# A change to a kernel

A Trainium2 kernel in raw Bass. Each change is traced through the code before it is run; then its result is given, and at the end why.

## The inputs

From the reference program:

~~~python
kernel_name = 'mk_vit_tower_cls_d4_tok_img768_r4_22caa5'
~~~

The reference program's inputs, by name, type and shape:

~~~text
x: float32 [64, 3, 84, 84]
cls_tok: float32 [1, 1, 192]
L0_tok_conv_w: float32 [192, 3, 16, 16]
L0_tok_conv_b: float32 [192]
L0_tok_pos_table: float32 [1024, 192]
L0_attn_qA: float32 [192, 48]
L0_attn_qB: float32 [48, 192]
L0_attn_kA: float32 [192, 48]
L0_attn_kB: float32 [48, 192]
L0_attn_vA: float32 [192, 48]
L0_attn_vB: float32 [48, 192]
L0_attn_o_w: float32 [192, 192]
L0_ffn_gate_w: float32 [192, 32]
L0_ffn_gate_b: float32 [32]
L0_ffn_w1: float32 [32, 192, 768]
L0_ffn_b1: float32 [32, 768]
L0_ffn_w2: float32 [32, 768, 192]
L0_ffn_b2: float32 [32, 192]
L1_attn_qkv_w: float32 [2304, 192]
L1_attn_proj_w: float32 [192, 768]
L1_attn_proj_b: float32 [192]
L1_attn_tab_kv: float32 [30, 64]
L1_attn_tab_kh: float32 [30, 64]
L1_attn_tab_vv: float32 [30, 64]
L1_attn_tab_vh: float32 [30, 64]
L1_ffn_Wg: float32 [192, 8]
L1_ffn_W1: float32 [8, 192, 768]
L1_ffn_b1: float32 [8, 768]
L1_ffn_W2: float32 [8, 768, 192]
L1_ffn_b2: float32 [8, 192]
L2_attn_qkv_w: float32 [576, 192]
L2_attn_proj_w: float32 [192, 192]
L2_attn_proj_b: float32 [192]
L2_attn_rand_matrix: float32 [12, 16, 32]
L2_ffn_ln1_g: float32 [192]
L2_ffn_ln1_b: float32 [192]
L2_ffn_in_w: float32 [576, 192]
L2_ffn_in_b: float32 [576]
L2_ffn_out_w: float32 [192, 192]
L2_ffn_out_b: float32 [192]
L2_ffn_mlp_w1: float32 [192, 768]
L2_ffn_mlp_b1: float32 [768]
L2_ffn_mlp_w2: float32 [768, 192]
L2_ffn_mlp_b2: float32 [192]
L2_ffn_ln2_g: float32 [192]
L2_ffn_ln2_b: float32 [192]
L2_ffn_gate_w: float32 [4, 192]
L2_ffn_gate_b: float32 [4]
L2_ffn_exp_w1: float32 [4, 192, 768]
L2_ffn_exp_b1: float32 [4, 768]
L2_ffn_exp_w2: float32 [4, 768, 192]
L2_ffn_exp_b2: float32 [4, 192]
L3_attn_Wq: float32 [192, 192]
L3_attn_bq: float32 [192]
L3_attn_Wk: float32 [192, 192]
L3_attn_bk: float32 [192]
L3_attn_Wv: float32 [192, 192]
L3_attn_bv: float32 [192]
L3_attn_Wo: float32 [192, 192]
L3_attn_bo: float32 [192]
L3_ffn_g1: float32 [192]
L3_ffn_b1: float32 [192]
L3_ffn_g2: float32 [192]
L3_ffn_b2: float32 [192]
L3_ffn_Wr: float32 [192]
L3_ffn_br: float32 []
L3_ffn_Wq: float32 [192, 192]
L3_ffn_bq: float32 [192]
L3_ffn_Wk: float32 [192, 192]
L3_ffn_bk: float32 [192]
L3_ffn_Wv: float32 [192, 192]
L3_ffn_bv: float32 [192]
L3_ffn_Wo: float32 [192, 192]
L3_ffn_bo: float32 [192]
L3_ffn_Wm: float32 [192, 192]
L3_ffn_bm: float32 [192]
L3_ffn_W1: float32 [192, 768]
L3_ffn_bf1: float32 [768]
L3_ffn_W2: float32 [768, 192]
L3_ffn_bf2: float32 [192]
~~~

## The kernel

This version passes the check below. Parts that the changes do not touch are left out, as marked.

~~~python
import numpy as np
import concourse.bass as bass
from concourse import mybir
from contextlib import ExitStack
F32 = mybir.dt.float32
F32R = mybir.dt.float32r
I32 = mybir.dt.int32
ALU = mybir.AluOpType
ACT = mybir.ActivationFunctionType
AX = mybir.AxisListType
D = 192
DA = 128
DB = D - DA
IMG, SLOT = 64, 26
SIDE = 5
TOK = IMG * SLOT
TILES = TOK // 128
HID = 768
HC = HID // 128
PIX = 768
BLOCKS = [(0, 3), (3, 3), (6, 3), (9, 4)]
RAW = 2 * HID + HC * D
# ... lines 23 to 28 left out
        self.sem, self.at = sem, at
class Attention:
    def __init__(self, dram, kind, H, d, G, qk, qcol, vcol, C, dve_steps, scale=1.0, bias=None, vb=None, ob=None,
# ... lines 32 to 34 left out
        self.scale, self.bias, self.vb, self.ob, self.no = scale, bias, vb, ob, no
        self.no_q = 4 if kind == "performer" else NC
        self.R, self.NC, self.HCH, self.low_rank, self.mix = R, NC, H // NC, low_rank, mix
class Columns:
# ... lines 39 to 43 left out
    def __getitem__(self, name):
        a, w = self.at[name]
        return slice(a, a + w)
    def lo(self, name):
        return self.at[name][0]
SHAPE_COLS = Columns([("ident", 128), ("head16", 6), ("head32", 3), ("head64", 2), ("cos", SLOT), ("sin", SLOT),
                      ("causal", SLOT), ("halfnorm", D), ("relv", 50), ("relh", 50), ("order8", 8)])
DATA_COLS = Columns([("L0_b1", 32 * HC), ("L1_b1", 8 * HC), ("L2m_b1", HC), ("L2e_b1", 4 * HC), ("L3_b1", HC),
                     ("L2f_qb", 2), ("L2f_kb", 2), ("L3a_qb", 2), ("L3a_kb", 2), ("L3f_qb", 2), ("L3f_kb", 2),
                     ("L1_ob", 2), ("L2a_ob", 2), ("L2f_ob", 2), ("L3a_ob", 2), ("L3f_ob", 2),
                     ("ln_L2f1", 4), ("ln_L2f2", 4), ("ln_L3f1", 4), ("ln_L3f2", 4),
# ... lines 55 to 57 left out
ROW_COLS = Columns([("ones", 128), ("L0_gb", 32), ("L1_gb", 8), ("L2_gb", 4),
                    ("L3_br", 2), ("L2f_vb", D), ("L3a_vb", D), ("L3f_vb", D), ("L2m_b2", D), ("L3_b2", D),
                    ("L3_bo", D), ("L3_bm", D)])
def vit_tower(nc, a, out, stop=99):
    ctx = ExitStack()
    def sb(name, shape, dt=F32, scope=None):
        return (scope or ctx).enter_context(nc.sbuf_tensor(name, shape, dt))
# ... lines 65 to 70 left out
    with ctx:
        h_tok = sb("h_tok", [128, TILES, D])
        y_tok = sb("y_tok", [128, TILES, D])
        n_tok = sb("n_tok", [128, TILES, D])
        feat = sb("feat", [128, 2, TOK])
        XP = TOK + 8
        xa_hi = sb("xa_hi", [128, XP], F32R)
        xa_lo = sb("xa_lo", [128, XP], F32R)
        xb = sb("xb", [128, XP], F32R)
        shp = sb("shp", [128, SHAPE_COLS.n])
        dat = sb("dat", [128, DATA_COLS.n])
        row = sb("row", [1, ROW_COLS.n])
        gate = sb("gate", [128, TILES, 32])
        gate_t = feat[0:32, 1, :]
        gsc = feat[:, 0, :].rearrange("p (k n) -> p k n", k=4)
        stats = sb("stats", [128, TILES, 6])
        mv = sb("mv", [128, TILES, 2])
        rstd = sb("rstd", [128, 4, TILES])
        sml = sb("sml", [128, 160])
        gw_hi = sb("gw_hi", [128, 2, 32], F32R)
        gw_lo = sb("gw_lo", [128, 2, 32], F32R)
        ex = ExitStack()
        raw = [sb(f"raw{j}", [128, RAW], scope=ex) for j in range(2)]
        w1_hi = [sb(f"w1_hi{j}", [128, 2, HID], F32R, ex) for j in range(2)]
        w1_lo = [sb(f"w1_lo{j}", [128, 2, HID], F32R, ex) for j in range(2)]
        w2 = [sb(f"w2_{j}", [128, HC, 2 * D], F32R, ex) for j in range(2)]
# ... lines 97 to 102 stand in the diff
        conv_w = sb("conv_w", [128, PIX // 128, D], scope=cv)
        tok0 = sb("tok0", [128, TILES, D], scope=cv)
        conv_row = sb("conv_row", [1, TOK + D], scope=cv)
        cv.close()
        AW, NARROW = 5760, 2304
        nr = ExitStack()
        sb("wp_narrow", [128, NARROW], F32R, nr)
        spare = sb("spare", [128, AW - NARROW], scope=nr)
        nr.close()
        at = ExitStack()
        wp_hi = sb("wp_hi", [128, AW], F32R, at)
        wp_lo = sb("wp_lo", [128, AW], F32R, at)
        xs = sb("xs", [128, 3, 512], F32R, at)
        o_hi = sb("o_hi", [128, 6 * 208], F32R, at)
        o_lo = sb("o_lo", [128, 6 * 208], F32R, at)
# ... lines 118 to 136 left out
        bank = [pb(f"bank{j}") for j in range(8)]
        pix_in = [ctx.enter_context(nc.semaphore(f"pix_in{c}")) for c in range(PIX // 128)]
        names = ["consts_in", "conv_in", "phase_done", "dve_step", "act_step", "pool_step",
                 "w_in0", "w_in1", "w_split", "h_full", "h_act", "h_split", "y_full", "y_used", "att_in",
# ... lines 141 to 160 left out
        def beside(phase, *others):
# ... lines 162 to 166 left out
            all_of = (phase,) + others
# ... lines 168 to 174 left out
        def conv_phase():
            b = base(job_full=TILES, job_used=TILES)
            def tensor(pe):
                pe.wait_ge(s["conv_in"].sem, 32)
                PC = PIX // 128
                def product(t, c):
                    nc.tensor.matmul(bank[t % 8][:, 0:D], pix[:, c, 128 * t:128 * t + 128], conv_w[:, c, :],
                                     start=c == 0, stop=False)
                def bias(t):
                    nc.tensor.matmul(bank[t % 8][:, 0:D], conv_row[0:1, 128 * t:128 * t + 128],
# ... lines 185 to 190 left out
                for t in range(8):
                    bias(t)
                for t in range(8, TILES):
# ... lines 194 to 196 left out
                    bias(t)
            def vector(dve):
                dve.wait_ge(s["consts_in"].sem, 16 * CONSTS)
                for t in range(TILES):
                    dve.wait_ge(s["job_full"].sem, b["job_full"] + t + 1)
                    nc.vector.tensor_tensor(h_tok[:, t, :], bank[t % 8][:, 0:D], tok0[:, t, :],
                                            ALU.add).then_inc(s["job_used"].sem, 1)
            phases.append(dict(tensor=tensor, vector=vector))
        def norm_phase(src, dst, *others):
            b = base(dve_step=2 * TILES + 2, act_step=1, scale_full=1)
            ON_DVE = 7
            def vector(dve):
                for t in range(TILES):
                    nc.vector.bn_stats(stats[:, t, :], src[:, t, :]).then_inc(s["dve_step"].sem, 1)
# ... lines 211 to 220 left out
                                               ALU.mult).then_inc(s["scale_full"].sem, 1)
                for t in range(ON_DVE):
                    nc.vector.tensor_scalar(dst[:, t, :], src[:, t, :], mv[:, t, 0:1], rstd[:, 2, t:t + 1],
                                            ALU.subtract, ALU.mult)
            def scalar(act):
                preload(ACT.Sqrt)
                act.wait_ge(s["dve_step"].sem, b["dve_step"] + 2 * TILES + 1)
                nc.scalar.activation(rstd[:, 1, :], rstd[:, 0, :], ACT.Sqrt).then_inc(s["act_step"].sem, 1)
                act.wait_ge(s["scale_full"].sem, b["scale_full"] + 1)
                for t in range(ON_DVE, TILES):
                    nc.scalar.activation(dst[:, t, :], src[:, t, :], ACT.Identity, bias=rstd[:, 3, t:t + 1],
                                         scale=rstd[:, 2, t:t + 1])
            phases.append(beside(dict(vector=vector, scalar=scalar), *others))
        def transpose_b(o, x):
            ident = shp[:, SHAPE_COLS["ident"]]
# ... lines 236 to 242 stand in the diff
                return bank[2 * i][:, 0:128 * n], bank[2 * i + 1][:, 0:128 * n]
            def tensor(pe):
                for i, (t0, n) in enumerate(TBLK):
                    if norm_of is not None:
                        pe.wait_ge(s["normed"].sem, b["normed"] + i + 1)
                    pa, pbk = banks(i, n)
                    for j in range(n):
                        y = src[:, t0 + j, :]
                        nc.tensor.transpose(pa[:, 128 * j:128 * j + 128], y[:, 0:DA], ident)
                        ins = transpose_b(pbk[:, 128 * j:128 * j + 128], y)
                    ins.then_inc(s["t_full"].sem, 1)
            def scalar(act):
                def root(i):
                    t0, n = TBLK[i]
# ... lines 257 to 259 left out
                def normalise(i):
                    t0, n = TBLK[i]
                    act.wait_ge(s["scale_full"].sem, b["scale_full"] + i + 1)
                    for t in range(t0, t0 + n):
                        ins = nc.scalar.activation(src[:, t, :], norm_of[:, t, :], ACT.Identity,
                                                   bias=rstd[:, 3, t:t + 1], scale=rstd[:, 2, t:t + 1])
                    ins.then_inc(s["normed"].sem, 1)
                def high(i):
                    t0, n = TBLK[i]
                    act.wait_ge(s["t_full"].sem, b["t_full"] + i + 1)
                    for part in range(2):
                        src_p = banks(i, n)[part]
                        c = slice(128 * t0, 128 * (t0 + n))
                        for o in ((feat[:, part, c],) if ln else ((xa_hi, xb)[part][:, c],)):
                            if ln:
                                g = DATA_COLS.lo(ln) + part
                                ins = nc.scalar.activation(o, src_p, ACT.Identity, bias=dat[:, g + 2:g + 3],
# ... lines 277 to 282 stand in the diff
                    root(0)
                    root(1)
                    normalise(0)
                    root(2)
                    normalise(1)
                    root(3)
                    high(0)
                    normalise(2)
                    normalise(3)
                else:
                    high(0)
                for i in range(1, 4):
                    high(i)
            def vector(dve):
                def statistics(i):
                    t0, n = TBLK[i]
                    first = b["dve_step"] + 2 * t0 + i
                    for t in range(t0, t0 + n):
                        nc.vector.bn_stats(stats[:, t, :], norm_of[:, t, :]).then_inc(s["dve_step"].sem, 1)
# ... lines 302 to 316 left out
                if norm_of is not None:
# ... lines 318 to 325 left out
                for i, (t0, n) in enumerate(TBLK):
                    dve.wait_ge(s["hi_full"].sem, b["hi_full"] + i + 1)
                    c = slice(128 * t0, 128 * (t0 + n))
                    pa, pbk = banks(i, n)
                    va, vb = (feat[:, 0, c], feat[64:128, 1, c]) if ln else (pa, pbk[64:128, :])
                    if ln:
                        nc.vector.tensor_copy(xa_hi[:, c], feat[:, 0, c]).then_inc(s["hi_step"].sem, 1)
                        nc.vector.tensor_copy(xb[:, c], feat[:, 1, c]).then_inc(s["hi_step"].sem, 1)
                        dve.wait_ge(s["hi_step"].sem, b["hi_step"] + 2 * i + 2)
                    nc.vector.tensor_tensor(xa_lo[:, c], va, xa_hi[:, c].bitcast(F32), ALU.subtract)
                    nc.vector.tensor_tensor(xb[64:128, c], vb, xb[64:128, c].bitcast(F32), ALU.subtract)\
                        .then_inc(s["lo_full"].sem, 1)
            if norm_of is None:
                for name in ("dve_step", "root", "normed", "scale_full", "t_used"):
                    signals[name].at = b[name]
            phases.append(beside(dict(tensor=tensor, scalar=scalar, vector=vector), *others))
        def five(o, wh, wl, xh, xl, xbt, w_first, start=True, stop=True):
            parts = [(wh[0], xh), (wh[0], xl), (wl[0], xh), (wh[1], xbt), (wl[1], xbt)]
            for n, (w, x) in enumerate(parts):
                l, r = (w, x) if w_first else (x, w)
                ins = nc.tensor.matmul(o, l, r, start=start and n == 0, stop=stop and n == 4)
            return ins
        def gates(E, g_col, gb_col, kind):
# ... lines 349 to 354 left out
            def logits(pe):
                pe.wait_ge(s["dve_step"].sem, b["dve_step"] + 2)
                NJ = TOK // 4
                for j in range(4):
                    c = slice(NJ * j, NJ * (j + 1))
                    five(bank[j][0:E, 0:NJ], [gw_hi[:, 0, 0:E], gw_hi[:, 1, 0:E]],
                         [gw_lo[:, 0, 0:E], gw_lo[:, 1, 0:E]], xa_hi[:, c], xa_lo[:, c], xb[:, c], True)\
                        .then_inc(s["job_full"].sem, 1)
                pe.wait_ge(s["job_used"].sem, b["job_used"] + 4)
                for t in range(TILES):
                    o = bank[0][:, E * t:E * t + E]
                    ins = nc.tensor.matmul(o, gate_t[0:E, 128 * t:128 * t + 128],
                                           shp[0:E, SHAPE_COLS.lo("ident"):SHAPE_COLS.lo("ident") + E],
# ... lines 368 to 372 left out
            def turn(pe):
                pe.wait_ge(s["job_full"].sem, b["job_full"] + 6)
                for t in range(TILES):
                    if t >= 3:
                        pe.wait_ge(s["t_used"].sem, b["t_used"] + t - 2)
                    nc.tensor.transpose(bank[1 + t % 3][0:E, 0:128], gate[:, t, 0:E],
                                        shp[:, SHAPE_COLS["ident"]]).then_inc(s["t_full"].sem, 1)
                pe.wait_ge(s["t_used"].sem, b["t_used"] + TILES)
            def exponents(act):
                NJ = TOK // 4
                for j in range(4):
                    act.wait_ge(s["job_full"].sem, b["job_full"] + j + 1)
                    nc.scalar.activation(gate_t[0:E, NJ * j:NJ * (j + 1)], bank[j][0:E, 0:NJ], ACT.Identity)\
# ... lines 386 to 391 left out
            def keep_turned(act):
                for t in range(TILES):
                    act.wait_ge(s["t_full"].sem, b["t_full"] + t + 1)
                    nc.scalar.activation(gate_t[0:E, 128 * t:128 * t + 128], bank[1 + t % 3][0:E, 0:128],
                                         ACT.Identity).then_inc(s["t_used"].sem, 1)
            def vector(dve):
                n = [b["dve_step"]]
                link = chain(dve, s["dve_step"], n)
                w = dat[:, DATA_COLS[g_col]].rearrange("p (k e) -> p k e", k=2)
# ... lines 401 to 403 left out
                lg = bank[0][:, 0:TILES * E].rearrange("p (t e) -> p t e", e=E)
# ... lines 405 to 458 left out
        def split_weights(pool, b, e, j, i, before_low=None):
# ... lines 460 to 463 left out
            r2 = raw[j][:, 2 * HID:RAW].rearrange("p (c n) -> p c n", c=HC)
            nc.gpsimd.tensor_copy(w1_hi[j][:, :, :], r1).then_inc(s["w_split"].sem, 1)
# ... lines 466 to 469 left out
            nc.gpsimd.tensor_tensor(w1_lo[j][:, :, :], r1, w1_hi[j][:, :, :].bitcast(F32),
# ... lines 471 to 474 left out
        def experts_phase(E, dram, b1_col, b2_col, res, func, weights, gating=None):
            b = base(h_full=24 * E, h_act=24 * E, h_split=24 * E, y_full=TILES * (E + 1),
# ... lines 477 to 508 left out
            def tensor(pe):
                if gating:
                    gating["tensor"][0](pe)
                def second_biases():
                    if gating:
                        gating["tensor"][1](pe)
                    for t in range(TILES):
                        if t >= 4:
                            pe.wait_ge(s["y_used"].sem, b["y_used"] + t - 3)
                        if E == 1:
                            l, r = row[0:1, ROW_COLS["ones"]], row[0:1, ROW_COLS[b2_col]]
                        else:
                            l, r = gate_t[0:E, 128 * t:128 * t + 128], dat[0:E, DATA_COLS[b2_col]]
                        nc.tensor.matmul(bank[t % 4][:, 0:D], l, r, start=True, stop=True)\
                            .then_inc(s["y_full"].sem, 1)
# ... lines 524 to 537 stand in the diff
                        n = TILES * (e + 1) + t0 + t
                        if t == 0:
                            pe.wait_ge(s["h_split"].sem, b["h_split"] + 24 * e + 6 * k + 6)
                        pe.wait_ge(s["y_used"].sem, b["y_used"] + n - (3 if t0 + t else 0))
                        o = bank[(t0 + t) % 4]
                        c = slice(128 * t, 128 * t + 128)
                        for m in range(HC):
                            nc.tensor.matmul(o[:, 0:2 * D], hid_hi[k % 2][:, m, c], w2[j][:, m, :],
                                             start=m == 0, stop=False)
                            ins = nc.tensor.matmul(o[:, 0:D], hid_lo[k % 2][:, m, c], w2[j][:, m, 0:D],
                                                   start=False, stop=m == HC - 1)
                        ins.then_inc(s["y_full"].sem, 1)
                def body(e, j, i):
                    pe.wait_ge(s["w_split"].sem, b["w_split"] + 4 * (e + 1))
                    up(e, j, 0)
# ... lines 553 to 559 left out
            def scalar(act):
# ... lines 561 to 563 left out
                def body(e, j, i):
                    for k, (t0, nt) in enumerate(BLOCKS):
                        for m in range(HC):
                            n = 24 * e + 6 * k + m
                            act.wait_ge(s["h_full"].sem, b["h_full"] + n + 1)
                            act.wait_ge(s["h_split"].sem, b["h_split"] + n - 2)
                            col = DATA_COLS.lo(b1_col) + m
                            hold(act)
                            bias = dat[:, col:col + 1] if E == 1 else dat[:, bass.ds(HC * e + col, 1)]
                            nc.scalar.activation(hid[(6 * k + m) % 3][:, 0:128 * nt],
                                                 bank[4 + (6 * k + m) % 4][:, 0:128 * nt], func,
                                                 bias=bias).then_inc(s["h_act"].sem, 1)
# ... lines 576 to 578 left out
            def vector(dve):
                if gating:
                    gating["vector"](dve)
                def add_second_biases():
                    for t in range(TILES):
                        dve.wait_ge(s["y_full"].sem, b["y_full"] + t + 1)
                        nc.vector.tensor_tensor(res[:, t, :], bank[t % 4][:, 0:D], res[:, t, :],
                                                ALU.add).then_inc(s["y_used"].sem, 1)
                def split(e, j, k):
                    t0, nt = BLOCKS[k]
                    w = 128 * nt
# ... lines 590 to 593 left out
                    for m in range(HC):
                        n = 24 * e + 6 * k + m
                        dve.wait_ge(s["h_act"].sem, b["h_act"] + n + 1)
# ... lines 597 to 603 left out
                def gather(e, j, k):
                    t0, nt = BLOCKS[k]
                    for t in range(t0, t0 + nt):
                        n = TILES * (e + 1) + t
                        dve.wait_ge(s["y_full"].sem, b["y_full"] + n + 1)
                        o = bank[t % 4]
# ... lines 610 to 616 left out
                def body(e, j, i):
                    split(e, j, 0)
                    if is_first(e):
                        add_second_biases()
                    for k in range(1, 4):
                        split(e, j, k)
# ... lines 623 to 626 left out
        def add_back_phase(res, *others):
            b = base(t_full=TILES, t_used=TILES)
            ident = shp[:, SHAPE_COLS["ident"]]
            def tensor(pe):
                for t in range(TILES):
                    if t >= 8:
                        pe.wait_ge(s["t_used"].sem, b["t_used"] + t - 7)
                    c = slice(128 * t, 128 * t + 128)
                    nc.tensor.transpose(bank[t % 8][:, 0:128], feat[:, 0, c], ident)
                    nc.tensor.transpose(bank[t % 8][:, 64:192], feat[:, 1, c], ident)\
                        .then_inc(s["t_full"].sem, 1)
            def vector(dve):
                for t in range(TILES):
                    dve.wait_ge(s["t_full"].sem, b["t_full"] + t + 1)
                    nc.vector.tensor_tensor(res[:, t, :], bank[t % 8][:, 0:D], res[:, t, :],
                                            ALU.add).then_inc(s["t_used"].sem, 1)
            phases.append(beside(dict(tensor=tensor, vector=vector), *others))
        def quantise_phase(x):
            b = base(dve_step=10, t_full=1, job_full=1)
            v = x[:, :, :].rearrange("p t d -> p (t d)")
            q = y_tok[:, :, :].rearrange("p t d -> p (t d)")
            top, one, sc, inv = (sml[:, 150 + j:151 + j] for j in range(4))
            def tensor(pe):
                pe.wait_ge(s["dve_step"].sem, b["dve_step"] + 1)
                nc.tensor.transpose(bank[0][0:1, 0:128], top, shp[:, SHAPE_COLS["ident"]])\
                    .then_inc(s["t_full"].sem, 1)
                pe.wait_ge(s["dve_step"].sem, b["dve_step"] + 4)
                nc.tensor.matmul(bank[1][:, 0:1], row[0:1, ROW_COLS["ones"]], one[0:1, :], start=True, stop=True)\
                    .then_inc(s["job_full"].sem, 1)
            def vector(dve):
# ... lines 657 to 659 left out
                link(nc.vector.tensor_reduce(one[0:1, :], bank[0][0:1, 0:128], AX.X, ALU.max))
# ... lines 661 to 663 left out
                link(nc.vector.tensor_copy(sc, bank[1][:, 0:1]))
# ... lines 665 to 672 left out
        def route_phase():
# ... lines 674 to 678 left out
            NJ = TOK // 4
# ... lines 680 to 698 left out
            def tensor(pe):
                pe.wait_ge(s["dve_step"].sem, b["dve_step"] + 2)
                for j in range(4):
                    c = slice(NJ * j, NJ * (j + 1))
                    five(bank[j][0:2, 0:NJ], [gw_hi[:, 0, 0:2], gw_hi[:, 1, 0:2]],
                         [gw_lo[:, 0, 0:2], gw_lo[:, 1, 0:2]], xa_hi[:, c], xa_lo[:, c], xb[:, c], True)\
                        .then_inc(s["job_full"].sem, 1)
                pe.wait_ge(s["bridge"].sem, b["bridge"] + 112)
                for x in range(12):
                    r, j = BROADCAST[x]
                    pe.wait_ge(s["job_used"].sem, b["job_used"] + (4 if x < 4 else x + 1))
                    src = (w_row, s_row, m_row)[r]
                    nc.tensor.matmul(bank[4 + x % 4][:, 0:NJ], row[0:1, ROW_COLS["ones"]],
                                     src[:, NJ * j:NJ * (j + 1)], start=True, stop=True).then_inc(s["job_full"].sem, 1)
            def scalar(act):
                for j in range(4):
                    act.wait_ge(s["job_full"].sem, b["job_full"] + j + 1)
                    nc.scalar.activation(s_row[:, NJ * j:NJ * (j + 1)], bank[j][0:1, 0:NJ], ACT.Sigmoid,
                                         bias=row[0:1, ROW_COLS.lo("L3_br"):ROW_COLS.lo("L3_br") + 1])\
                        .then_inc(s["job_used"].sem, 1)
            def vector(dve):
                link = chain(dve, s["dve_step"], [b["dve_step"]])
                w = dat[:, DATA_COLS["L3_r"]].rearrange("p (k e) -> p k e", k=2)
# ... lines 722 to 740 left out
                for x in range(12):
                    r, j = BROADCAST[x]
                    dve.wait_ge(s["job_full"].sem, b["job_full"] + 4 + x + 1)
                    p = bank[4 + x % 4][:, 0:NJ]
                    c = slice(NJ * j, NJ * (j + 1))
                    mc = slice(NJ // SLOT * j, NJ // SLOT * (j + 1))
                    if r == 0:
                        nc.vector.tensor_tensor(o_f[:, 0:NJ], feat[:, 0, c], p, ALU.mult)
                        link(nc.vector.tensor_tensor(o_f[:, NJ:2 * NJ], feat[:, 1, c], p, ALU.mult))
                        nc.vector.tensor_reduce(pool[:, :, mc], o_f[:, 0:2 * NJ].rearrange(
# ... lines 751 to 753 left out
                    elif r == 1:
                        for k in range(2):
                            t = nc.vector.tensor_tensor(
                                o_f[:, NJ * k:NJ * (k + 1)].rearrange("p (m t) -> p m t", t=SLOT),
                                p.rearrange("p (m t) -> p m t", t=SLOT),
                                pool[:, k, mc].unsqueeze(2).to_broadcast(g3), ALU.mult)
                        t.then_inc(s["job_used"].sem, 1)
                        dve.wait_ge(s["job_used"].sem, b["job_used"] + 4 + x + 1)
                        link(nc.vector.tensor_tensor(feat[:, :, c], feat[:, :, c], o_f[:, 0:2 * NJ].rearrange(
                            "p (c n) -> p c n", c=2), ALU.add))
                    else:
# ... lines 765 to 768 left out
                        link(nc.vector.tensor_tensor(feat[:, :, c], feat[:, :, c],
# ... lines 770 to 775 left out
        mask_b = n_tok[:, :, :].rearrange("p t d -> p (t d)")[:, 0:TOK]
        ROUTE = [0]
        def add_phase(dst, src):
            def vector(dve):
                nc.vector.tensor_tensor(dst[:, :, :], dst[:, :, :], src[:, :, :], ALU.add)
            phases.append(dict(vector=vector))
        def attention_weights(cfg, after):
# ... lines 783 to 797 left out
            def tensor(pe):
# ... lines 799 to 802 left out
                for m in range(5):
                    f = (0, 0, 1, 1, 2)[m]
                    for k in range(2):
# ... lines 806 to 808 left out
                        nc.tensor.matmul(bank[n % 4][:, 0:D], low[:, 256 * f + 128 * k:256 * f + 128 * k + 128],
                                         low[:, 768 + D * m:768 + D * m + D], start=True, stop=True)\
                            .then_inc(s["job_full"].sem, 1)
            def scalar(act):
                for m in range(5 if low_rank else 0):
                    for k in range(2):
# ... lines 815 to 817 left out
                        nc.scalar.activation(wp_raw[:, c:c + D], bank[n % 4][:, 0:D], ACT.Identity)\
# ... lines 819 to 822 left out
                nc.scalar.activation(wp_hi[:, 0:cols], wp_raw[:, 0:cols], ACT.Identity)\
# ... lines 824 to 833 left out
        def attention_phase(cfg):
# ... lines 835 to 859 left out
            dve_order += [("+shift", 0), ("+shift", 1), "split"]
# ... lines 861 to 909 left out
            def qcols(c):
                return slice(c * QW, c * QW + n)
            def wo(w, k, c0):
                return w[:, 2 * cfg.C + k * D + c0:2 * cfg.C + k * D + c0 + 128]
            def bank_of(x):
                return bank[6 + x % 2]
# ... lines 916 to 924 left out
            def gpsimd(pool):
                def stage(i):
                    for p, y in enumerate((xa_hi, xa_lo, xb)):
# ... lines 928 to 931 left out
                if rel_kind:
                    nc.gpsimd.memset(rel_table, 0.0).then_inc(s["rel_table"].sem, 1)
                    pool.wait_ge(s["rel_table"].sem, b["rel_table"] + 1)
                    for k in range(4):
                        nc.gpsimd.tensor_copy(rel_table[32 * k:32 * k + 20, 64 * k:64 * k + 64],
                                              dat[32 * k:32 * k + 20, DATA_COLS["tabv"]])\
# ... lines 938 to 949 left out
            def tensor(pe):
# ... lines 951 to 954 left out
                def scores(body, i, g):
# ... lines 956 to 961 left out
                    o = bank[4 + g % 2]
# ... lines 963 to 971 left out
                def rel_scores(body, g):
                    o = job(body, ("rel", g))
                    for im in range(4):
                        m = SLOT * (4 * g + im)
                        for c in range(NC):
                            ins = nc.tensor.matmul(o[32 * im:32 * im + 32, 40 * c:40 * c + 40],
                                                   q_t[0:R, c * QW + m:c * QW + m + 32],
                                                   dat[0:R, DATA_COLS["tabk"]], start=True, stop=True)
                    ins.then_inc(s["job_full"].sem, 1)
                def values(body, g):
# ... lines 982 to 994 left out
                    for v in range(halves):
                        pe.wait_ge(s["av_used"].sem, b["av_used"] + halves * t + v - 3)
                        hold(pe)
                        ob = bank[halves * g + v]
# ... lines 999 to 1027 left out
                def projections(body, ys):
                    m = bass.ds(n * (body.i + 1), n)
                    for y in ys:
# ... lines 1031 to 1033 left out
                        five(o[0:R, 0:n], w_pair(wp_hi, c0, R), w_pair(wp_lo, c0, R), xa_hi[:, m], xa_lo[:, m],
                             xb[:, m], True).then_inc(s["job_full"].sem, 1)
                def features(body, f):
                    first = 0 if f == "fq" else 2
                    pe.wait_ge(s["qk_ready"].sem, b["qk_ready"] + 2 * (body.i + 1) + (1 if f == "fk" else 2))
                    for c in range(4):
                        o = job(body, (f, c))[0:96, 0:n]
                        r0 = DATA_COLS.lo("rand") + D * (c // 2) + 96 * (c % 2)
                        h0 = SHAPE_COLS.lo("halfnorm") + 96 * (c % 2)
                        nc.tensor.matmul(o, dat[0:96, r0:r0 + 96], k_t[0:96, first + c // 2, 0:n],
# ... lines 1044 to 1047 left out
                def value_projections(body):
                    pe.wait_ge(s["staged"].sem, b["staged"] + 3 * (body.i + 2))
                    hold(pe)
                    for g in range(G):
                        for v in range(halves):
                            o = job(body, ("v", (g, v)))[:, 0:WH]
                            c0 = cfg.vcol + WH * v
                            gc = slice(128 * g, 128 * g + 128)
                            ins = five(o, w_pair(wp_hi, c0, WH), w_pair(wp_lo, c0, WH), xs[:, 0, gc],
# ... lines 1057 to 1061 left out
                def project_out(body):
                    pe.wait_ge(s["o_split"].sem, b["o_split"] + body.i + 1)
                    for k in range(2):
                        o = job(body, ("out", k))[:, 0:n]
                        c0 = 64 * k
                        if no == 2:
                            ins = five(o, [wo(wp_hi, 0, c0), wo(wp_hi, 1, c0)], [wo(wp_lo, 0, c0), wo(wp_lo, 1, c0)],
                                       o_hi[:, 0:n], o_lo[:, 0:n], o_hi[:, n:2 * n], True, stop=not cfg.mix)
                            if cfg.mix:
                                five(o, [wo(wp_hi, 2, c0), wo(wp_hi, 3, c0)], [wo(wp_lo, 2, c0), wo(wp_lo, 3, c0)],
                                     mixed[:, 0, :], mixed[:, 1, :], mixed[:, 2, :], True, start=False, stop=False)
                                for y, name in enumerate(("L3_bo", "L3_bm")):
                                    r0 = ROW_COLS.lo(name) + c0
                                    ins = nc.tensor.matmul(o, row[0:1, r0:r0 + 128], mask_b[0:1, bass.ds(n * body.i, n)],
                                                           start=False, stop=y == 1)
                        else:
                            for f in range(no):
                                fc = slice(n * f, n * f + n)
# ... lines 1080 to 1106 left out
            def scalar(act):
# ... lines 1108 to 1111 left out
                def projections(body, ys):
                    if cfg.kind != "performer":
                        act.wait_ge(s["k_done"].sem, b["k_done"] + body.i + 1)
                    for y in ys:
                        kind, c = qk[y]
                        p = job(body, ("qk", y))[0:R, 0:n]
                        if cfg.kind == "performer":
                            ins = nc.scalar.activation(k_t[0:R, y, 0:n], p, ACT.Identity,
                                                       scale=float(cfg.d) ** -0.25)
# ... lines 1121 to 1124 left out
                        if cfg.bias:
                            col = DATA_COLS.lo(cfg.bias + {"q": "_qb", "k": "_kb"}[kind]) + c
                            ins = nc.scalar.activation(dst, p, ACT.Identity, bias=dat[0:R, col:col + 1])
                        else:
                            ins = nc.scalar.activation(dst, p, ACT.Identity)
# ... lines 1130 to 1143 left out
                def value_projections(body):
                    for g in range(G):
                        for v in range(halves):
                            nc.scalar.activation(v_t[:, g * W + WH * v:g * W + WH * v + WH],
                                                 job(body, ("v", (g, v)))[:, 0:WH], ACT.Identity)\
                                .then_inc(s["job_used"].sem, 1)
                def rel_scores(body, g):
                    nc.scalar.activation(rel[g][:, :, :].rearrange("p h r -> p (h r)"),
                                         job(body, ("rel", g))[:, 0:240], ACT.Identity)\
                        .then_inc(s["job_used"].sem, 1)
                def exponents(i, g):
# ... lines 1155 to 1157 left out
                    nc.scalar.activation(p_t[g % 2][:, 0:H, 0:SLOT], z_t[g % 2][:, 0:H, :],
                                         ACT.Exp, scale=cfg.scale).then_inc(s["p_full"].sem, 1)
                def values(body, g):
                    t = G * body.i + g
                    if rel_kind:
                        nc.scalar.activation(rel_mass[g], job(body, ("mass", g))[:, 0:384], ACT.Identity)\
                            .then_inc(s["job_used"].sem, 1)
                    for v in range(halves):
                        act.wait_ge(s["av_full"].sem, b["av_full"] + halves * t + v + 1)
                        nc.scalar.activation(o_t[g % 2][:, v * WH:v * WH + WH], bank[halves * g + v][:, 0:WH],
                                             ACT.Identity).then_inc(s["av_used"].sem, 1)
                def turn(body, g):
                    if g == 0:
                        act.wait_ge(s["o_split"].sem, b["o_split"] + body.i)
                    for v in range(halves):
                        o = job(body, ("t", (g, v)))
                        m = no // halves
                        src = o[:, 0:128 * m].rearrange("p (c b s) -> p c b s", c=m, b=4)[:, :, :, 0:SLOT]
                        dst = o_f[:, 0:no * n].rearrange("p (c g b s) -> p c g b s", c=no, g=G, b=4)[
                            :, v * m:v * m + m, g, :, :]
                        nc.scalar.activation(dst, src, ACT.Identity).then_inc(s["job_used"].sem, 1)
                def project_out(body):
                    for k in range(2):
                        o = job(body, ("out", k))[:, 0:n]
                        hold(act)
                        dst = feat[:, k, bass.ds(n * body.i, n)]
                        if cfg.ob:
                            col = DATA_COLS.lo(cfg.ob) + k
                            ins = nc.scalar.activation(dst, o, ACT.Identity, bias=dat[:, col:col + 1])
                        else:
                            ins = nc.scalar.activation(dst, o, ACT.Identity)
# ... lines 1189 to 1212 left out
            def vector(dve):
# ... lines 1214 to 1239 left out
                def shift(body, i, g):
                    t = G * i + g
                    j = g % 2
                    sc = bank[4 + j][:, 0:H * SLOT].rearrange("p (h s) -> p h s", s=SLOT)
# ... lines 1244 to 1274 left out
                    src = sc
                    if cfg.kind == "causal":
# ... lines 1277 to 1279 left out
                        src = z
                    if cfg.kind == "rel":
# ... lines 1282 to 1293 left out
                        m0 = m12[:, 2, :].unsqueeze(2)
                        link(nc.vector.tensor_tensor(m0, rl[:, :, 0:1], rl[:, :, 10:11], ALU.add))
                        nc.vector.tensor_tensor(z[:, :, 0:1], sc[:, :, 0:1], m0, ALU.add)
# ... lines 1297 to 1301 left out
                        src = z
                    link(nc.vector.tensor_reduce(mx, src, AX.X, ALU.max))
                    nc.vector.tensor_tensor(z, src, bc(mx.unsqueeze(2), n3), ALU.subtract)\
# ... lines 1305 to 1344 left out
                def split_result(body):
                    i = body.i
                    dve.wait_ge(s["job_used"].sem, b["job_used"] + body.nth(("t", (G - 1, halves - 1))) + 1)
                    if cfg.mix:
# ... lines 1349 to 1352 left out
                        nc.vector.tensor_copy(mixed[:, 0, :], feat[:, 0, bass.ds(n * i, n)])
                        link(nc.vector.tensor_copy(mixed[:, 2, :], feat[:, 1, bass.ds(n * i, n)]))
                        nc.vector.tensor_tensor(mixed[:, 1, :], feat[:, 0, bass.ds(n * i, n)],
                                                mixed[:, 0, :].bitcast(F32), ALU.subtract)
                        nc.vector.tensor_tensor(mixed[64:128, 2, :], feat[64:128, 1, bass.ds(n * i, n)],
# ... lines 1358 to 1396 left out
        qk4 = [("q", 0), ("q", 1), ("k", 0), ("k", 1)]
        std = dict(H=12, d=16, G=4, qk=qk4, qcol=lambda x: 96 * x, vcol=2 * D, C=3 * D)
        l0 = Attention("L0_att", "causal", 6, 32, 4, [(k, c) for k in ("q", "qr", "k", "kr") for c in range(2)],
                    lambda x: 96 * x, 4 * D, 5 * D, 25, scale=32 ** -0.5, low_rank=True)
        l1 = Attention("L1_att", "rel", 12, 64, 2, [(k, c) for k in ("q", "k") for c in range(6)],
                    lambda x: 128 * x, 12 * 128, 18 * 128, 35, scale=0.125, ob="L1_ob", no=6, R=128, NC=6)
        l2a = Attention("L2_att", "performer", dve_steps=17, ob="L2a_ob", NC=4, **std)
        l2f = Attention("L2_fat", "softmax", dve_steps=17, scale=0.25, bias="L2f", vb="L2f_vb", ob="L2f_ob", **std)
        l3a = Attention("L3_att", "log2", dve_steps=41, bias="L3a", vb="L3a_vb", ob="L3a_ob", **std)
        l3f = Attention("L3_fat", "softmax", dve_steps=19, scale=0.25, bias="L3f", vb="L3f_vb", ob="L3f_ob", mix=True,
                     **std)
        def attention(cfg, res, *others):
            attention_phase(cfg)
            add_back_phase(res, *others)
        conv_phase()
# ... lines 1412 to 1424 stand in the diff
        attention(l2a, h_tok)
        norm_phase(h_tok, y_tok, attention_weights(l2f, len(phases)))
# ... lines 1427 to 1436 stand in the diff
        norm_phase(h_tok, n_tok, attention_weights(l3a, len(phases)))
        quantise_phase(n_tok)
        features_phase(n_tok)
        attention(l3a, h_tok)
        norm_phase(h_tok, y_tok)
        features_phase(n_tok, ln="ln_L3f1", norm_of=y_tok)
        ROUTE[0] = len(phases)
        route_phase()
# ... lines 1445 to 1451 stand in the diff
        loads = [(shp[:, :], a["shape_pack"]), (dat[:, :], a["data_pack"]), (row[:, :], a["row_pack"]),
                 (tok0[:, :, :], a["tok0"])]
        CONSTS = len(loads)
        started = [n for n in names if signals[n] and n not in
                   ("consts_in", "conv_in", "w_in0", "w_in1", "att_in", "out_done", "bridge", "phase_done", "holds")]
        def run(eng, kind):
            for n, ph in enumerate(phases):
                if kind in ph:
                    ph[kind](eng)
                if kind != "gpsimd":
                    eng.drain().then_inc(s["phase_done"].sem, 1)
                eng.wait_ge(s["phase_done"].sem, 3 * (n + 1))
        @block.sync
        def _(sp):
            for dst, src in ((conv_w[:, :, :], a["conv_w"]), (conv_row[:, :], a["conv_row"])):
                sp.dma_start(dst, src).then_inc(s["conv_in"].sem, 16)
            for c in range(PIX // 128):
                sp.dma_start(pix[:, c, :], a["pixels"][:, c, :]).then_inc(pix_in[c], 16)
            for dst, src in loads:
                sp.dma_start(dst, src).then_inc(s["consts_in"].sem, 16)
# ... lines 1472 to 1475 left out
            sp.dma_start(out, h_tok[:, :, :]).then_inc(s["out_done"].sem, 16)
# ... lines 1477 to 1497 left out
def shape_pack():
    o = np.zeros((128, SHAPE_COLS.n), np.float32)
    p = np.arange(128)
    o[p, SHAPE_COLS.lo("ident") + p] = 1
    for name, d, rows in (("head16", 16, 96), ("head32", 32, 96), ("head64", 64, 128)):
        r = np.arange(rows)
        o[r, SHAPE_COLS.lo(name) + r // d] = 1
# ... lines 1505 to 1529 left out
def expert_pack(w1, w2):
    E = w1.shape[0]
# ... lines 1532 to 1537 left out
    o[:, :, 2 * HID:] = w2.reshape(E, HC, 128, D).transpose(0, 2, 1, 3).reshape(E, 128, HC * D)
    return o
def chunked_bias(b):
    return b.reshape(-1, HC, 128).transpose(2, 0, 1).reshape(128, -1)
def layout(i):
    g = {k: np.asarray(v) for k, v in i.items()}
    f = np.float32
    dat = np.zeros((128, DATA_COLS.n), f)
    row = np.zeros((1, ROW_COLS.n), f)
    def col(name, v):
        dat[:v.shape[0], DATA_COLS[name]] = v
# ... lines 1549 to 1560 left out
    for name, gg, bb in (("ln_L2f1", g["L2_ffn_ln1_g"], g["L2_ffn_ln1_b"]), ("ln_L2f2", g["L2_ffn_ln2_g"], g["L2_ffn_ln2_b"]),
                         ("ln_L3f1", g["L3_ffn_g1"], g["L3_ffn_b1"]), ("ln_L3f2", g["L3_ffn_g2"], g["L3_ffn_b2"])):
# ... lines 1563 to 1594 left out
    row[0, ROW_COLS.lo("L3_br")] = g["L3_ffn_br"]
# ... lines 1596 to 1605 left out
    arrays = {
        "conv_row": np.concatenate([(np.arange(TOK) % SLOT != 0).astype(f), g["L0_tok_conv_b"]])[None],
        "shape_pack": shape_pack(), "data_pack": dat, "row_pack": row,
# ... lines 1609 to 1652 left out
~~~

## The check

Each version is built for the chip and then run in the instruction-level simulator with its race detector on. The run must end, and the outputs must be finite and agree with the reference within bounds. A version can fail by a data race, a semaphore race, a deadlock, NaN or inf, wrong values, a read of memory that it has not written, or a refusal by the build. The simulator fills memory that was never written with NaN and refuses most reads of bytes that still belong to an earlier tile. The race detector takes semaphore waits and drains, with what follows from them, as order. Queue order serves between TensorE's matmuls and transposes, except in the row-tile case below; on another engine it does not order a compute instruction's write after an earlier compute instruction's read, whatever the distance. It also counts as data races, when nothing orders them, two engines on one PSUM bank and 32-partition quadrant, reads included; two matmuls from different row tiles of one tiling mode into one bank and quadrant; and two Pool instructions in which different Q7 cores both read or both write the same 16 partitions, the cores being counted from each operand's start partition. A wait on an engine's compute instruction covers its earlier compute instructions. Most reads of SBUF or PSUM bytes last written under another tensor's name are refused, padding included.

## Change 1, to the kernel above

~~~diff
--- before.py
+++ after.py
@@ -97,6 +97,7 @@
         hid = [sb(f"hid{j}", [128, 512], scope=ex) for j in range(3)]
         hid_hi = [sb(f"hid_hi{j}", [128, HC, 512], F32R, ex) for j in range(2)]
         hid_lo = [sb(f"hid_lo{j}", [128, HC, 512], F32R, ex) for j in range(2)]
+        xc = sb("xc", [128, XP], F32R, ex)
         ex.close()
         cv = ExitStack()
         pix = sb("pix", [128, PIX // 128, TOK], scope=cv)
@@ -236,7 +237,7 @@
             nc.tensor.transpose(o, x[:, DB:D], ident)
             return nc.tensor.transpose(o[0:DB, :], x[:, DA:D], ident)
         TBLK = [(0, 2), (2, 4), (6, 4), (10, 3)]
-        def features_phase(src, *others, ln=None, norm_of=None):
+        def features_phase(src, *others, ln=None, norm_of=None, twin=False):
             b = base(t_full=4, t_used=4, dve_step=2 * TILES + 4, root=4, normed=4, hi_full=4, scale_full=4, lo_full=4, hi_step=8 if ln else 0)
             ident = shp[:, SHAPE_COLS["ident"]]
             def banks(i, n):
@@ -277,6 +278,9 @@
                                                            scale=dat[:, g:g + 1])
                             else:
                                 ins = nc.scalar.activation(o, src_p, ACT.Identity)
+                    if twin:
+                        x = feat[64:128, 1, c] if ln else src_p[64:128, :]
+                        ins = nc.scalar.activation(xc[64:128, c], x, ACT.Identity)
                     ins.then_inc(s["hi_full"].sem, 1)
                 if norm_of is not None:
                     preload(ACT.Sqrt)
@@ -524,14 +528,20 @@
                 def up(e, j, k):
                     t0, nt = BLOCKS[k]
                     c = slice(128 * t0, 128 * (t0 + nt))
-                    for m in range(HC):
-                        n = 24 * e + 6 * k + m
-                        pe.wait_ge(s["h_act"].sem, b["h_act"] + n - 3)
-                        o = bank[4 + (6 * k + m) % 4][:, 0:128 * nt]
-                        mc = slice(128 * m, 128 * m + 128)
-                        five(o, [w1_hi[j][:, 0, mc], w1_hi[j][:, 1, mc]],
-                             [w1_lo[j][:, 0, mc], w1_lo[j][:, 1, mc]],
-                             xa_hi[:, c], xa_lo[:, c], xb[:, c], True).then_inc(s["h_full"].sem, 1)
+                    for m0 in range(0, HC, 2):
+                        for m in (m0, m0 + 1):
+                            n = 24 * e + 6 * k + m
+                            pe.wait_ge(s["h_act"].sem, b["h_act"] + n - 3)
+                            o = bank[4 + (6 * k + m) % 4][:, 0:128 * nt]
+                            mc = slice(128 * m, 128 * m + 128)
+                            nc.tensor.matmul(o, w1_hi[j][:, 0, mc], xa_hi[:, c], start=True, stop=False)
+                            nc.tensor.matmul(o, w1_hi[j][:, 0, mc], xa_lo[:, c], start=False, stop=False)
+                            nc.tensor.matmul(o, w1_lo[j][:, 0, mc], xa_hi[:, c], start=False, stop=False)
+                            nc.tensor.matmul(o, w1_hi[j][:, 1, mc], xb[:, c], start=False, stop=False)
+                        for m, r, x in ((m0, slice(0, 64), xb), (m0 + 1, slice(64, 128), xc)):
+                            o = bank[4 + (6 * k + m) % 4][:, 0:128 * nt]
+                            nc.tensor.matmul(o, w1_lo[j][r, 1, 128 * m:128 * m + 128], x[r, c], start=False,
+                                             stop=True).then_inc(s["h_full"].sem, 1)
                 def down(e, j, k):
                     t0, nt = BLOCKS[k]
                     for t in range(nt):
@@ -1412,13 +1422,13 @@
         features_phase(n_tok, attention_weights(l0, 1), norm_of=h_tok)
         load, split, w = expert_weights(32, a["L0_exp"], len(phases) + 1)
         attention(l0, h_tok, load)
-        features_phase(n_tok, split, norm_of=h_tok)
+        features_phase(n_tok, split, norm_of=h_tok, twin=True)
         g = gates(32, "L0_g", "L0_gb", "softmax")
         experts_phase(32, a["L0_exp"], "L0_b1", "L0_b2", h_tok, ACT.Gelu, w, g)
         features_phase(n_tok, attention_weights(l1, len(phases)), norm_of=h_tok)
         load, split, w = expert_weights(8, a["L1_exp"], len(phases) + 1)
         attention(l1, h_tok, load)
-        features_phase(n_tok, split, norm_of=h_tok)
+        features_phase(n_tok, split, norm_of=h_tok, twin=True)
         g = gates(8, "L1_g", None, "top1")
         experts_phase(8, a["L1_exp"], "L1_b1", "L1_b2", h_tok, ACT.Silu, w, g)
         features_phase(n_tok, attention_weights(l2a, len(phases)), norm_of=h_tok)
@@ -1427,10 +1437,10 @@
         features_phase(n_tok, ln="ln_L2f1", norm_of=y_tok)
         load, split, w = expert_weights(1, a["L2_mlp"], len(phases) + 1)
         attention(l2f, y_tok, load, split)
-        features_phase(y_tok)
+        features_phase(y_tok, twin=True)
         experts_phase(1, a["L2_mlp"], "L2m_b1", "L2m_b2", y_tok, ACT.Gelu, w)
         load, split, w = expert_weights(4, a["L2_exp"], len(phases))
-        features_phase(n_tok, load, split, ln="ln_L2f2", norm_of=y_tok)
+        features_phase(n_tok, load, split, ln="ln_L2f2", norm_of=y_tok, twin=True)
         g = gates(4, "L2_g", "L2_gb", "top2")
         experts_phase(4, a["L2_exp"], "L2e_b1", "L2e_b2", y_tok, ACT.Gelu, w, g)
         add_phase(h_tok, y_tok)
@@ -1445,7 +1455,7 @@
         phases.append(attention_weights(l3f, len(phases)))
         load, split, w = expert_weights(1, a["L3_mlp"], len(phases) + 1)
         attention(l3f, y_tok, load, split)
-        features_phase(n_tok, ln="ln_L3f2", norm_of=y_tok)
+        features_phase(n_tok, ln="ln_L3f2", norm_of=y_tok, twin=True)
         experts_phase(1, a["L3_mlp"], "L3_b1", "L3_b2", y_tok, ACT.Gelu, w)
         add_phase(h_tok, y_tok)
         block = ctx.enter_context(nc.Block())
~~~

### Trace

1. The diff, hunk by hunk.
- A new SBUF tensor `xc`, [128, XP] F32R, last in the `ex` scope; XP = 1672, so 6688 bytes per partition.
- `features_phase` gains `twin=False`.
- In `high(i)`, with `twin`, one ScalarE `activation` writes `xc[64:128, c]` from `feat[64:128, 1, c]` (with `ln`) or from `src_p[64:128, :]`. The `hi_full` increment moves onto it.
- `up` runs m in pairs: four full-K matmuls per m, then two K=64 matmuls, rows 0:64 with `xb` and rows 64:128 with `xc`. It touches banks 4 to 7, `h_act` and `h_full`.
- Five calls gain `twin=True`: before the L0, L1, L2 MLP (no ln), L2 experts (`ln_L2f2`) and L3 MLP (`ln_L3f2`).

2. Space. The scope `ex` in bytes: raw 21504, w1_hi 12288, w1_lo 12288, w2 18432, hid 6144, hid_hi 24576, hid_lo 24576, together 119808; with `xc` 126496. The printed permanent tensors without `dat`: tokens 29952, feat 13312, xa/xb 20064, shp 2068, row 6072, and gate, stats, mv, rstd, sml, gw 3440, together 74908. About 208 KiB = 212992 is usable, which leaves 11588 bytes for `dat` and anything unseen. The visible and implied `dat` columns (about 1470) need near 5900. Lines 55 to 57 and 65 to 70 are left out, so the exact total cannot be formed; nothing printed exceeds the space.

3. Does the new arithmetic equal the old? `transpose_b` first writes columns 64:192 to rows 0:128, then columns 128:192 over rows 0:64, so both halves of `pbk` hold features 128:192. `xb[0:64]` is the high part; `xb[64:128]` becomes the low part by the subtract. The old fifth product was w_lo·x_hi + w_lo·x_lo. The new one is w_lo·x_hi from rows 0:64, or the same from rows 64:128 with `xc` as the high value. It needs the weights duplicated over both halves, which the fourth product already relies on, and `w1_lo` is written over `[:, :, :]`. The dropped term is low times low, tiny. The values agree.

4. Banks and row tiles in `up`. k=0, m0=0: banks 4 and 5; m0=2: 6 and 7; m0=4: 4 and 5. k=1, m0=0: 6+0=6, banks 6 and 7. k=3, m0=4: 22, banks 6 and 7. As 6k+m0 is even, row tile 0 always finishes an even bank and row tile 64 an odd one. Could two row tiles of the 64-row mode share a bank and quadrant? No: the parity separates them. Full-K matmuls in the same bank are of another mode. `down` and the second biases use banks 0 to 3. Each bank holds one open group, cleared by its own `start=True`, so the pair does not disturb one another's written bits.

5. Semaphores in `up`. For m0+1 the wait is `h_act` >= n0-2, and it now stands before `h_full` of m0. ScalarE's job n0-3 needs `h_full` n0-2, given by the previous pair, and `h_split` >= n0-5. Neither depends on job n0. First pair: the thresholds are b-3 and b-2, met at once. Middle, n0=6: job 7 waits for 4 finished activations, whose `h_full` are given within up(0). Last, n0=22: job 23 waits for 20. No cycle. The two `h_full` increments are issued m0 then m0+1, and the Trainium skill's TensorE page states that matmuls complete in program order, concurrent tiles included. The wait for n0+1 is therefore met by its own increment.

6. First writer of `xc`. The activations cover TBLK (0,2), (2,4), (6,4), (10,3), that is columns 0:1664 of rows 64:128. The reads take rows 64:128 up to column 128·13 = 1664. Padding and rows 0:64 are never read. The phase end (drain plus `phase_done`) orders ScalarE's writes before the PE's reads. No printed attention phase stands between a twin phase and its experts, so the bytes keep the name `xc`.

7. Non-ln twin, first used before L0 experts. ScalarE reads `src_p` with part = 1, the bank `pbk`, already awaited through `t_full`. It writes `xc` only. VectorE reads the bank after `hi_full` i+1, now on the last ScalarE instruction, which covers the earlier ones. Partition start 64 with 64 rows is used on both sides. ScalarE and VectorE meet on no bank.

8. ln twin, block i=0 of `ln_L2f2`, c = 0:256. The part = 1 trip issues `nc.scalar.activation(o, src_p, ...)` with o = `feat[:, 1, 0:256]`. The next ScalarE instruction is `nc.scalar.activation(xc[64:128, c], x, ...)` with x = `feat[64:128, 1, 0:256]`. That is a read of rows 64:128 which the preceding instruction is still writing. What orders them? The only increment is `ins.then_inc(s["hi_full"].sem, 1)`, now after the read, on the new instruction. There is no `act.wait_ge` between the two and no drain; the full text of `high` is visible at that place.

9. Does queue order on ScalarE close it? Its queue is FIFO, but that does not make the earlier write land before the next instruction reads. The Trainium skill's VectorE page records same-engine read-after-write without a semaphore as unsafe: a VectorE op reading the tail just written sees stale columns, and a ScalarE accumulator output used as the next `scale` is stale. Outside TensorE the detector takes only waits and drains, with what follows from them, as order between engine instructions. The same file orders this kind of pair on VectorE: `tensor_copy` to `xa_hi` and `xb` increments `hi_step`, and `dve.wait_ge(s["hi_step"].sem, ...)` comes before the subtract. Nothing equivalent stands here. The pair repeats for all four blocks, i=3 with c = 1280:1664 included, and again in `ln_L3f2`.

10. Weighing. The matmul pairing, semaphores and bank use trace clean, and the space sum shows no overrun. The three non-ln twin phases come first and hold. The unordered read of `feat[64:128, 1, c]` behind its own writer in `ln_L2f2` stands on every schedule. The forecast is a data race on SBUF, first met in that phase.

Verdict before the run: it fails with a data race (chance of passing: 6 in 100).

### Result

The version failed with a data race.

~~~text
RaceCondition: Single-core race (core 0)
READ(feat) without proper synchronization with prior op WRITE(feat) which is Activation instruction #1804, but this READ is only synchronized with Activation instructions through #1796.
Prior Instruction I-3305 : ACT Activation out=[dt.float32@feat_set+1664:[[3328, 128], [1, 256]]] in=[dt.float32@bank1_set:[[512, 128], [1, 256]], dt.float32@dat_set+305:[[1470, 128], [1, 1]], dt.float32@dat_set+303:[[1470, 128], [1, 1]], 0] func=ActivationFunctionType.Identity 
Current Instruction I-3306 : ACT Activation out=[dt.float32r@xc_set+107008:[[1672, 64], [1, 256]]] in=[dt.float32@feat_set+214656:[[3328, 64], [1, 256]], 0, 1, 0] func=ActivationFunctionType.Identity  update:S[hi_full]++1
~~~

## Trying a fix

Step 8 found this fault. I-3305 is the `ln_L2f2` write of `feat` from `bank1` in block 0. I-3306 reads `feat` at 214656 = 64·3328 + 1664, its rows 64:128, into `xc`. It is Activation #1804 against a synchronized #1796.

~~~diff
--- before.py
+++ after.py
@@ -280,6 +280,12 @@
                                 ins = nc.scalar.activation(o, src_p, ACT.Identity)
                     if twin:
-                        x = feat[64:128, 1, c] if ln else src_p[64:128, :]
-                        ins = nc.scalar.activation(xc[64:128, c], x, ACT.Identity)
+                        x = src_p[64:128, :]
+                        if ln:
+                            g = DATA_COLS.lo(ln) + 1
+                            ins = nc.scalar.activation(xc[64:128, c], x, ACT.Identity,
+                                                       bias=dat[64:128, g + 2:g + 3],
+                                                       scale=dat[64:128, g:g + 1])
+                        else:
+                            ins = nc.scalar.activation(xc[64:128, c], x, ACT.Identity)
                     ins.then_inc(s["hi_full"].sem, 1)
                 if norm_of is not None:
~~~

The twin now applies the same scale and bias directly to rows 64:128 of the awaited bank, so it no longer reads `feat`; all four blocks of `ln_L2f2` and `ln_L3f2` use this path. VectorE still waits for `hi_full` on the last activation. No instruction, increment or byte is added. The remaining risk is a fault in the later L2 or L3 expert phases, which the stopped run may have hidden; their pairing matches the earlier phases. Chance of passing: 90 in 100.

The patched version passed the check.

The run confirms that the `feat` read was the fault and shows no second one; the patched version was not run on a chip. The patch cures the fault: the `ln` twin takes its values from the bank. No order is added, and the pairing is kept whole. In the cause, "It is Activation #1804" follows I-3306 but belongs to the writer, I-3305. No other printed place needs mending.

## Why change 1 failed

The deciding rule is the check's: outside TensorE only semaphore waits and drains, with what follows from them, give order, also between two instructions of one engine. Before the change ScalarE only wrote `feat` in `high(i)`, and VectorE, its reader in that phase, first waited on `hi_full`.

Chip harm is unclear. The Trainium skill's VectorE page measured stale same-engine reads for a VectorE tail and for a ScalarE accumulator output used as `scale`; here the late read is a tensor input of a ScalarE instruction.

The trace in hindsight. The forecast was right, by the right cause. Steps 8 and 9 decided it.

One slip, in step 5: job n0-3 "needs `h_full` n0-2, given by the previous pair". The previous pair is n0-2 and n0-1; the count n0-2 comes from the pair n0-4 and n0-3. The conclusion of no cycle is unaffected.

Step 2 rested on left-out lines. The message prints 1470 columns for `dat`, so 5880 bytes, inside the 11588 left, and the build succeeded. Step 3 leaned on unseen weight duplication. The patched version keeps the pairing and passed, so in the simulator its values, banks and semaphores hold.

To carry over. When an added instruction on an engine other than TensorE reads bytes that an earlier instruction of the same engine writes, look for a wait or drain that orders the two, and check each branch of a conditional source separately, since here only the `ln` branch read freshly written SBUF.
